# A change to a kernel

A Trainium2 kernel in raw Bass. Each change is traced through the code before it is run; then its result is given, and at the end why.

## The inputs

From the reference program:

~~~python
kernel_name = 'mk_gnn_preln_d2_gnn_r8_2c0e8a'
~~~

The reference program's inputs, by name, type and shape:

~~~text
x: float32 [3750, 256]
src: int32 [63750]
dst: int32 [63750]
edge_type_8: int32 [63750]
L0_gnn_conv_weights: float32 [8, 4, 256, 64]
L0_gnn_attn_l: float32 [8, 4, 64]
L0_gnn_attn_r: float32 [8, 4, 64]
L0_gnn_h_bias: float32 [256]
L1_gnn_W_in: float32 [256, 256]
L1_gnn_b_in: float32 [256]
L1_gnn_W_agg: float32 [3, 256, 256]
L1_gnn_W_self: float32 [3, 256, 256]
L1_gnn_b_hid: float32 [3, 256]
L1_gnn_W_out: float32 [256, 256]
L1_gnn_b_out: float32 [256]
~~~

## The kernel

This version passes the check below. Parts that the changes do not touch are left out, as marked.

~~~python
import concourse.bass as bass
from concourse import mybir
from collections import namedtuple
from contextlib import ExitStack, nullcontext
FP32 = mybir.dt.float32
BF16 = mybir.dt.bfloat16
F16 = mybir.dt.float16
I16 = mybir.dt.int16
I32 = mybir.dt.int32
ALU = mybir.AluOpType
ACT = mybir.ActivationFunctionType
AX = mybir.AxisListType
P = 128
N, E, F, R, H, D = 3750, 63750, 256, 8, 4, 64
# ... lines 15 to 17 left out
NC = 8
# ... lines 19 to 22 left out
U, G = 12, 3
QT = 4
NQT = U // QT
UH = U * H
TB = U * G
ADDED = U
TURNS = -(-E // (P * TB))
TURNS_SORTED = -(-(E + ADDED * N) // (P * TB))
SUBS = TURNS * G
CT, CR = 7, 4
T = CT * P
# ... lines 34 to 40 left out
WK, CQ = 16, 512
NQ = P // WK
NREAL = -(-N // WK)
NTW = NBLK * P // WK
W1, W2 = NREAL - 2 * SUBS, 2
# ... lines 46 to 54 left out
CHUNK_END = (6, 11, 17, 23, 28, 34, 40, SUBS - 1)
RM = H * (2 * U + U + 1)
MW = 3 * P
KB = 5
WLEN = 9600
Build = namedtuple("Build", "free pair evicted")
class Chain:
    def __init__(self, eng, sem, before=0):
        self.eng, self.sem, self.before, self.n = eng, sem, before, 0
    def link(self, ins):
        ins.then_inc(self.sem, 1)
        self.n += 1
        self.eng.wait_ge(self.sem, self.before + self.n)
def gnn_kernel(nc, x, src, dst, etype, conv_w, attn_l, attn_r, h_bias, w_in, b_in, w_agg, w_self,
               b_hid, w_out, b_out, out):
    ctx = ExitStack()
    with ctx:
# ... lines 72 to 74 left out
        def sb(name, shape, dt=FP32):
            return gat.enter_context(nc.sbuf_tensor(name, shape, dt))
# ... lines 77 to 85 left out
        passed = nc.alloc_semaphore("passed")
        s_ga = [nc.alloc_semaphore(f"rows_gathered{g}") for g in range(G * NQT)]
# ... lines 88 to 102 left out
        dst_tab = dram("dst_tab", [CT, P, P], I16)
        mask_tab = dram("mask_tab", [CT, P, MW])
# ... lines 105 to 110 left out
        flags_i = kept("flags_i", [1, 4], I32)
# ... lines 112 to 115 left out
        fidx_i = sb("fidx_i", [P, T + U], I32)
# ... lines 117 to 120 left out
        base_i = sb("base_i", [1, NS], I32)
        idx_ring = sb("idx_ring", [P, TB], I32)
        io_i = sb("io_i", [P, P + 1], I32)
# ... lines 124 to 129 left out
        wlr = sb("wlr", [P, K2, 2 * RH])
        eps_c = sb("eps_c", [P, 1])
        stats = sb("stats", [P, 2, 4, 6])
        mv = sb("mv", [P, 2, 4, 2])
        std = sb("std", [P, 2, 4])
        rstd = sb("rstd", [P, 2, 4])
        small = sb("small", [P, 64])
        turns_i = sb("turns_i", [1, 1], I32)
        cuts_i = sb("cuts_i", [1, NC + 1], I32)
        thr = sb("thr", [1, SUBS])
        win_f = sb("win_f", [P, NWIN])
        rel = sb("rel", [P, 8, DEPTH])
        lo_i = sb("lo_i", [1, NWIN], I32)
        past_i = sb("past_i", [1, NTW + 1], I32)
        code = side[:, 0:512].bitcast(F16).rearrange("p (s n) -> p s n", s=RING)
        other = side[:, 512:2560].bitcast(F16).rearrange("p (s n) -> p s n", s=RING)
        counts = side[:, 2560:3072].bitcast(F16).rearrange("p (s n) -> p s n", s=2)
        held = {}
        def turns_of(eng):
            return eng.value_load(turns_i[0:1, 0:1], min_val=TURNS, max_val=TURNS_SORTED)
        starts_held = []
        def tile_starts(dve, first, many):
# ... lines 152 to 155 left out
            return [dve.snap(r, min_val=0, max_val=T - DEPTH) for r in regs]
        built = Build(*[nc.alloc_semaphore(a) for a in ("pair_free", "pair_ready", "window_evicted")])
        s_rel = nc.alloc_semaphore("codes_shifted")
        s_stored = [nc.alloc_semaphore(f"window_stored{i}") for i in range(2)]
# ... lines 160 to 164 left out
        def window_dve(dve, w, par, k, lo):
            dve.wait_ge(s_rel, w + 1)
            dve.wait_ge(built.free, w * DEPTH + DEPTH)
            for j in range(DEPTH):
                s = par * DEPTH + j
# ... lines 170 to 179 left out
        def window_act(act, w, par, seq, bank):
            act.wait_ge(built.free, w * DEPTH + (DEPTH + RING))
            act.wait_ge(s_stored[par], seq * 16 + 16)
            act.activation(counts[:, par, :], PS[:, bank, :], ACT.Copy).then_inc(built.evicted, 1)
        def window_sp(sp, w, par):
            sp.wait_ge(built.evicted, w + 3)
            if not isinstance(w, int):
                sp.sem_inc(passed, 1)
            sp.dma_start(a_tab[bass.ds(w * P, P), :], counts[:, par, :]).then_inc(s_stored[par], 16)
        def when(eng, flag):
            if flag is None:
                return nullcontext()
            return eng.If(eng.value_load(flags_i[0:1, flag:flag + 1], min_val=0, max_val=1) > 0)
# ... lines 193 to 200 left out
        def wait_past(eng, s, count):
            if not isinstance(count, int) or count > 0:
                eng.wait_ge(s, count)
# ... lines 204 to 218 left out
        with nc.Block() as block:
# ... lines 220 to 240 left out
            def _(pool):
# ... lines 242 to 245 left out
                for a, v in zip((key, dstm, srcr, typr), (N - 1, -1, PADSRC, 0)):
                    pool.memset(a[:, CR:CT, :], float(v)).then_inc(s_tail, 1)
                pool.memset(fidx_i[:, CR * P:T + U], 0).then_inc(s_tail, 1)
                pool.memset(col_t[:, CR * P:T], -1.0).then_inc(s_tail, 1)
                pool.memset(code_t[:, CR * P:T], 0.0).then_inc(s_tail, 1)
                pool.memset(typ_t[:, CR * P:T], 0.0).then_inc(s_tail, 1)
                pool.memset(dstloc[:, CR * P:T], -1.0).then_inc(s_tail, 1)
                at = 0
                for c, end in enumerate(CHUNK_END):
                    pool.memset(thr[0:1, at:end + 1], float(c * CW)).then_inc(s_tail, 1)
                    at = end + 1
                pool.wait_ge(s_tail, 9 + NC)
            @block.vector
            def _(dve):
                for v, buf in zip((N - 1, -1, PADSRC, 0), raw):
                    dve.memset(buf[:, 3:CR, :], v).then_inc(s_pad, 1)
# ... lines 262 to 272 left out
                for buf, to in zip(raw, (key, dstm, srcr, typr)):
                    dve.tensor_copy(to[:, 0:CR, :], buf[:, 0:CR, :]).then_inc(s_cv, 1)
# ... lines 275 to 277 left out
        def tile_ends(flag=None):
            s_fc, s_tp, s_br = sem("ends_picked"), sem("ends_turned"), sem("ends_rowed")
            with nc.Block() as block:
                @block.vector
                def _(dve):
                    with when(dve, flag):
# ... lines 284 to 290 left out
                        dve.sem_inc(passed, 1)
# ... lines 292 to 340 left out
        def sort_edges(flag, key_array, other_array):
# ... lines 342 to 356 left out
            with nc.Block() as block:
# ... lines 358 to 374 left out
                def _(pool):
                    with when(pool, flag):
                        pool.iota(entry_i, pattern=[[1, SW]], base=0, channel_multiplier=SW).then_inc(s_e, 1)
                        with pool.Fori(0, SW // 4) as i:
                            for s in range(4):
                                pool.wait_ge(s_cp, i * 8 + 2 * s + 2)
                                pool.sem_inc(s_is, 1)
# ... lines 382 to 386 left out
                        pool.sem_inc(s_sd, 1)
# ... lines 388 to 396 left out
                def _(dve):
                    with when(dve, flag):
# ... lines 399 to 427 left out
                        dve.sem_inc(passed, 1)
                        with dve.Fori(0, N) as v:
# ... lines 430 to 439 left out
                            dve.sem_inc(passed, 1)
# ... lines 441 to 467 left out
        def tile_tables(c0, c1, flag=None):
            nc_ = c1 - c0
            cut_at = (c1 - c0) * P
            s_f, s_tt, s_te, s_mk, s_ms, s_bb = (sem("rows_made"), sem("rows_turned"), sem("tiles_made"),
# ... lines 472 to 475 left out
            with nc.Block() as block:
                @block.vector
                def _(dve):
                    with when(dve, flag):
# ... lines 480 to 498 left out
                        for i, to in enumerate((typ_t, dstloc, fidx_i, code_t, col_t)):
# ... lines 500 to 504 left out
                            at = c0 * P
                            while at < c1 * P:
# ... lines 507 to 521 left out
                                at = end
                @block.tensor
                def _(pe):
                    with when(pe, flag):
# ... lines 526 to 534 left out
                def _(pool):
                    with when(pool, flag):
                        m = mk_all[:, 0:nc_, :, :]
                        k = scaled[:, 0:nc_, :]
                        c = Chain(pool, s_mk)
# ... lines 540 to 547 left out
                def _(sp):
                    with when(sp, flag):
                        sp.wait_ge(s_mk, 6)
                        sp.dma_start(mask_tab[c0:c1, :, :].rearrange("c p n -> p c n"),
                                     mk_all[:, 0:nc_, :, :].rearrange("p c m j -> p c (m j)")).then_inc(s_ms, 16)
                        sp.dma_start(dst_tab[c0:c1, :, :].rearrange("c p j -> p c j"), dst16[:, 0:nc_, :]
                                     ).then_inc(s_ms, 16)
                        sp.wait_ge(s_ms, 32)
                        sp.sem_inc(passed, 1)
        tile_tables(0, CR)
        tile_tables(CR, CT, 2)
        s_w, s_wc, s_ws, s_ri, s_rw, s_xz = (sem("window_steps"), sem("windows_counted"), sem("window_sums"),
                                             sem("row_masks"), sem("row_masks_stored"), sem("x_zeroed"))
        ended, begun = [stg[:, 1792 + i * CT * NTW:1792 + (i + 1) * CT * NTW].rearrange("p (c w) -> p c w", c=CT)
                        for i in range(2)]
        hi, lo, many, upto, none, over = [stg[0:1, 5200 + 256 * i:5200 + 256 * i + NTW] for i in range(6)]
        csx = stg[0:1, 6800:6800 + NS * (U + 1)].rearrange("p (s t) -> p s t", s=NS)
        cbx = stg[0:1, 7800:7800 + NS * U].rearrange("p (s t) -> p s t", s=NS)
        cnx = work[0:1, 8192:8192 + NS * U].rearrange("p (s t) -> p s t", s=NS)
        subs_of = lambda a: a[0:1, 0:NS * U].rearrange("p (s t) -> p s t", s=NS)
        DUP = 14
        with nc.Block() as block:
            @block.vector
            def _(dve):
                dve.memset(x_all[:, NBLK - 1:32, :], 0.0).then_inc(s_xz, 1)
                c = Chain(dve, s_w)
                starts = win_f[:, 0:NTW].unsqueeze(1).to_broadcast([P, CT, NTW])
                first, last = small[:, 51:51 + CT], small[:, 4:4 + CT]
                c.link(dve.tensor_scalar(last, key[:, :, P - 1], float(NQ), None, ALU.mult))
                c.link(dve.tensor_tensor(ended, last.unsqueeze(2).to_broadcast([P, CT, NTW]), starts, ALU.is_lt))
                c.link(dve.tensor_scalar(first, key[:, :, 0], float(NQ), -float(P), ALU.mult, ALU.add))
                c.link(dve.tensor_tensor(begun, first.unsqueeze(2).to_broadcast([P, CT, NTW]), starts, ALU.is_lt))
                c.link(dve.memset(none, 0.0))
                same_t = stg[0:1, 8704:8704 + 512]
                c.link(dve.memset(small[0:1, 29:31], 0.0))
                at = 0
                while at < T - DUP:
                    size = min(512, T - DUP - at)
                    c.link(dve.tensor_tensor(same_t[:, 0:size], base_r[0:1, at + DUP:at + DUP + size],
                                             base_r[0:1, at:at + size], ALU.is_equal))
                    for k, upper in enumerate((TILES, TILES_SORTED)):
                        size_k = min(size, upper - DUP - at)
                        if size_k > 0:
                            c.link(dve.tensor_reduce(small[0:1, 34:35], same_t[:, 0:size_k], AX.X, ALU.add))
                            c.link(dve.tensor_tensor(small[0:1, 29 + k:30 + k], small[0:1, 29 + k:30 + k],
                                                     small[0:1, 34:35], ALU.add))
                    at += size
                c.link(dve.scalar_tensor_tensor(small[0:1, 29:30], small[0:1, 30:31], small[0:1, 26:27],
                                                small[0:1, 29:30], ALU.mult, ALU.add))
                dve.wait_ge(s_wc, 1)
                c.link(dve.tensor_scalar(hi, PS[0:1, 6, 0:NTW], small[0:1, 27:28], 1.0, ALU.min, ALU.max))
                c.link(dve.scalar_tensor_tensor(lo, hi, -1.0, PS[0:1, 5, 0:NTW], ALU.add, ALU.min))
                c.link(dve.tensor_tensor(many, hi, lo, ALU.subtract))
                c.link(dve.tensor_tensor_scan(upto, many, none, 0.0, ALU.add, ALU.add))
                c.link(dve.tensor_scalar(over, many, float(DEPTH), None, ALU.is_gt))
                c.link(dve.tensor_reduce(small[0:1, 30:31], over, AX.X, ALU.add))
                c.link(dve.tensor_tensor(small[0:1, 29:30], small[0:1, 29:30], small[0:1, 30:31], ALU.add))
                c.link(dve.tensor_scalar(flags_i[0:1, 1:2], small[0:1, 29:30], 0.0, None, ALU.is_gt))
# ... lines 606 to 608 left out
                c.link(dve.tensor_copy(past_i[:, 1:NTW + 1], upto))
                spots = TURNS_SORTED
                row = stg[0:1, 8704:8704 + spots]
                below = stg[0:1, 8768:8768 + (NC - 1) * spots].rearrange("p (c j) -> p c j", c=NC - 1)
                c.link(dve.tensor_copy(row, base_i[0:1, 0:spots * G:G]))
                c.link(dve.tensor_scalar(small[0:1, 36:36 + NC - 1], iota_w[0:1, 1:NC], float(CW), None, ALU.mult))
                c.link(dve.tensor_tensor(
                    below, row.unsqueeze(1).to_broadcast([1, NC - 1, spots]),
                    small[0:1, 36:36 + NC - 1].unsqueeze(2).to_broadcast([1, NC - 1, spots]), ALU.is_lt))
                c.link(dve.tensor_reduce(small[0:1, 44:44 + NC - 1], below, AX.X, ALU.add))
                c.link(dve.tensor_scalar(small[0:1, 26:27], small[0:1, 26:27], float(TURNS), None, ALU.add))
                c.link(dve.tensor_scalar(small[0:1, 44:44 + NC - 1], small[0:1, 44:44 + NC - 1], small[0:1, 26:27],
                                         None, ALU.min))
                c.link(dve.memset(cuts_i[0:1, 0:1], 0))
                c.link(dve.tensor_copy(cuts_i[0:1, 1:NC], small[0:1, 44:44 + NC - 1]))
                c.link(dve.tensor_copy(cuts_i[0:1, NC:NC + 1], turns_i[0:1, 0:1]))
            @block.tensor
            def _(pe):
                pe.wait_ge(s_w, 2)
                for c in range(CT):
                    pe.matmul(PS[0:1, 5, 0:NTW], ones[:, 0:1], ended[:, c, :], start=(c == 0), stop=(c == CT - 1))
                pe.wait_ge(s_w, 4)
                for c in range(CT):
                    mm = pe.matmul(PS[0:1, 6, 0:NTW], ones[:, 0:1], begun[:, c, :], start=(c == 0),
                                   stop=(c == CT - 1))
# ... lines 634 to 652 left out
            def _(sp):
# ... lines 654 to 665 left out
                at = 0
                for a, n in ((csx, U + 1), (cbx, U), (cnx, U)):
                    for h in range(H):
                        sp.dma_start(rm_tab[:, at:at + n].unsqueeze(0), a).then_inc(s_rw, 16)
                        at += n
                sp.wait_ge(s_rw, 16 * 3 * H)
# ... lines 672 to 674 left out
        def ln_stats(dve, rows, c, slot, stats_done, var_ready):
# ... lines 676 to 678 left out
            dve.sem_inc(passed, 1)
# ... lines 680 to 692 left out
        with nc.Block() as block:
            @block.vector
            def _(dve):
# ... lines 696 to 702 left out
                def step(c, slot, first, last):
                    if not last:
                        ln_stats(dve, x_rows(c + 1), c + 1, 1 - slot, s_bs, s_vr)
                    if not first:
                        wait_past(dve, s_tp, c - 1)
                    ln_finish(dve, x_rows(c), c, slot, s_sd, s_rs, s_hn, hN[:, slot, :, :])
                    if not isinstance(c, int) or c > 1:
                        keep(c - 2, slot)
# ... lines 711 to 732 left out
            def _(act):
# ... lines 734 to 736 left out
                def step(c, slot, first, last):
                    if not last:
                        roots(c + 1, 1 - slot)
                    act.wait_ge(s_tp, c + 1)
                    if not first:
                        wait_past(act, s_el, c - 1)
                    act.sem_inc(passed, 1)
                    banks = PS[:, 2 * slot:2 * slot + 2, :]
                    act.activation(hTs[:, slot, :, :], banks, ACT.Relu).then_inc(s_ht, 1)
                    act.activation(hT[:, :, bass.ds(c * CW, CW)], banks, ACT.Relu).then_inc(s_ht, 1)
# ... lines 747 to 749 left out
            def _(pe):
# ... lines 751 to 759 left out
                def step(c, slot, first, last):
                    pe.wait_ge(s_hn, c * 4 + 4)
                    if not first:
                        wait_past(pe, s_ht, 2 * (c - 1))
                    for b in range(4):
                        for k in range(K2):
                            mm = pe.transpose(PS[:, 2 * slot + k, b * P:(b + 1) * P],
                                              hN[:, slot, b, k * P:(k + 1) * P], ident[:, :])
                    mm.then_inc(s_tp, 1)
                    if not first:
                        halves(c - 1, 1 - slot)
# ... lines 771 to 773 left out
            def _(sp):
# ... lines 775 to 781 left out
                sp.wait_ge(s_et, 16 * NC)
# ... lines 783 to 823 left out
        by_head = lambda a: a.rearrange("p (h t) -> p h t", h=H)
# ... lines 825 to 828 left out
        (s_ix, s_gat, s_sa, s_sd, s_oh, s_db, s_ew, s_oT, s_er, s_sel, s_mk, s_c1, s_v, s_c2, s_r, s_c3, s_cd, s_c4,
# ... lines 830 to 839 left out
        def settle(eng, i):
            if not isinstance(i, int):
                eng.sem_inc(passed, 1)
        def num(i, j, per, plus):
            return i * (G * per) + (j * per + plus)
        def after(i, j, d):
            return i + (j + d) // G, (j + d) % G
        def window_no(i, j, k):
            return num(i, j, W2, W1 + k)
        def window_pair(i, j, k):
            return (W1 + k) % 2, num(i, j, 1, (W1 + k) // 2)
        def inside(i, j):
            return not isinstance(i, int) or i * G + j < SUBS
        X1_STEPS = 5
        s_xl = [sem(f"x_loaded{i}") for i in range(2)]
        def chunk(eng, c, turn):
            past, upto = [eng.value_load(cuts_i[0:1, c + j:c + j + 1], min_val=0, max_val=TURNS_SORTED) for j in range(2)]
            with eng.If(upto - past > 0):
                with eng.Fori(past, upto) as i:
                    turn(i)
            return upto
# ... lines 861 to 883 stand in the diff
                for slot in range(2):
                    pool.wait_ge(s_fs[slot], 16 * 2 * NBLK)
                pool.wait_ge(s_pr, 16)
                def gather(s, sem_, idx):
# ... lines 888 to 913 stand in the diff
                for slot in range(2):
                    act.sem_inc(s_stored[slot], 16)
                w = 0
                for b in range(NBLK):
                    for cc in range(4):
# ... lines 919 to 924 left out
                        act.copy(fout[:, slot, :, F:FE],
                                 elr[:, b, 0, 2 * cc * H:(2 * cc + 2) * H].rearrange("p (r h) -> p r h", r=2)
# ... lines 927 to 933 left out
                def weigh(i, j):
# ... lines 935 to 937 left out
                    act.activation(fac[:, 0:H], fac_x[:, 0:H], ACT.Exp).then_inc(s_fx, 1)
                def scale(i, j, q, half):
                    for u in range(half * QT // 2, (half + 1) * QT // 2):
                        s = j * U + q * QT + u
                        for h in range(H):
# ... lines 943 to 946 left out
                def index(i, j, q):
                    act.wait_ge(s_gat, num(i, j, NQT, q + 1 + NQT))
                    act.sem_inc(passed, 1)
                    t = (j * NQT + q) * QT
                    act.copy(idx_ring[:, t:t + QT], fidx_i[:, bass.ds(num(i, j, U, G * U + q * QT), QT)]).then_inc(s_ix, 1)
# ... lines 952 to 955 left out
                def step(i, j, last=False):
                    nxt = after(i, j, 1)
                    for half in range(2):
                        scale(i, j, 2, half)
                    if not isinstance(i, int):
                        for q in range(NQT):
                            index(i, j, q)
                    if not last:
                        act.wait_ge(s_rs, num(i, j, 2, 2))
                        weigh(*nxt)
                    keep(i, j)
                    for k in range(W2):
                        if not last:
                            if k == 0:
                                act.wait_ge(s_ex, num(*nxt, 1, 2))
                            scale(*nxt, 1, k)
                        window_act(act, window_no(i, j, k), *window_pair(i, j, k), BBS[0])
# ... lines 973 to 989 left out
                def part(c):
                    first = c == 0
                    if not first:
                        turned(c - 1)
                    if c < NC:
# ... lines 995 to 1004 stand in the diff
                        scale(0, 0, 1, half)
                walk(act, step, part, begin)
            @block.tensor
            def _(pe):
# ... lines 1009 to 1022 left out
                def er_of(i, j):
                    pe.wait_ge(s_oT, num(i, j, 1, 1))
                    pe.wait_ge(s_ew, num(i, j, 16, 16))
                    pe.wait_ge(s_sel, num(i, j, 1, 1))
                    settle(pe, i)
# ... lines 1028 to 1060 left out
                def quarter_sum(i, j, q):
                    pe.wait_ge(s_oh, num(i, j, NQT, q + 1))
                    if q:
                        pe.wait_ge(s_sa, num(i, j, NQT - 1, q))
# ... lines 1065 to 1073 left out
                    mm.then_inc(s_gat, 1)
                def step(i, j, last=False):
                    nxt, then = after(i, j, 1), after(i, j, 2)
                    if not last:
                        turn_scores(*nxt)
                    quarter_sum(i, j, 0)
                    if not last:
                        turn_ends(*nxt)
                    quarter_sum(i, j, 1)
                    if not last:
                        turn_carries(*nxt)
                    old_row(i, j)
                    quarter_sum(i, j, 2)
                    pe.wait_ge(s_rs, num(i, j, 2, 2))
                    settle(pe, i)
                    pe.matmul(PS[0:1, OUTS[j], 0:EXT], ones[0:1, 0:1], carried[:, 0:EXT], start=False, stop=True,
                              skip_group_check=True).then_inc(s_grp, 1)
                    if not last:
                        turn_back(*nxt)
                    if inside(*then):
                        er_of(*then)
                    for k in range(W2):
                        w = window_no(i, j, k)
                        window_pe(pe, w, window_pair(i, j, k)[0], BBS[0], w + 2)
                def part(c):
                    if c == 0:
                        return
                    d = c - 1
                    pe.wait_ge(s_hn, 4 * d + 4)
                    pe.wait_ge(s_tb, d + 1)
                    for b in range(4):
                        for k in range(K2):
                            mm = pe.transpose(BOUND[:, k, b * P:(b + 1) * P], hn[:, b, k * P:(k + 1) * P], ident[:, :])
                    mm.then_inc(s_t2, 1)
                    pe.wait_ge(s_ht, d + 1)
                    pe.wait_ge(s_w, 16 * 4)
                    for f in range(K2):
                        for k in range(K2):
                            mm = pe.matmul(BOUND[:, f, :], win[:, k, f * P:(f + 1) * P], k2(mid)[:, k, :],
                                           start=(k == 0), stop=(k == K2 - 1))
                    mm.then_inc(s_wi, 1)
                    pe.wait_ge(s_h0, 4 * d + 4)
                    for b in range(4):
                        for k in range(K2):
                            mm = pe.matmul(BOUND[:, b // 2, (b % 2) * F:(b % 2 + 1) * F],
# ... lines 1119 to 1125 stand in the diff
                    turn_ends(0, 0)
                    turn_carries(0, 0).then_inc(s_cd, 1)
                    turn_back(0, 0)
                pe.wait_ge(s_fe, 2 * 4 * NBLK)
                walk(pe, step, part, begin)
            @block.vector
            def _(dve):
# ... lines 1133 to 1139 left out
                dve.sem_inc(built.free, RING)
                dve.sem_inc(built.pair, 1)
                dve.sem_inc(built.evicted, 2)
                dve.sem_inc(s_gat, NQT)
                for s in (s_er, s_sel, s_ex, s_grp):
                    dve.sem_inc(s, 1)
                dve.sem_inc(s_ev, G)
                dve.sem_inc(s_in, 1)
# ... lines 1148 to 1156 left out
                def make_turned(i, j):
                    dve.wait_ge(s_db, num(i, j, 16, 16))
# ... lines 1159 to 1174 left out
                def score(i, j):
                    for q in range(NQT):
                        dve.wait_ge(s_ga[j * NQT + q], i * (16 * QT) + 16 * QT)
# ... lines 1178 to 1183 left out
                def scan(i, j):
                    dve.wait_ge(s_v, num(i, j, 1, 1))
                    dve.wait_ge(s_mk, num(i, j, 80, 80))
# ... lines 1187 to 1207 left out
                def bring(i, j):
                    dve.wait_ge(s_fx, num(i, j, 1, 1))
                    dve.wait_ge(s_grp, num(i, j, 1, 1))
                    dve.tensor_tensor(carried[:, 0:F].rearrange("p (h d) -> p h d", h=H),
                                      ROW_PS[:, 0:F].rearrange("p (h d) -> p h d", h=H),
                                      fac[:, 0:H].unsqueeze(2).to_broadcast([1, H, D]), ALU.mult).then_inc(s_rs, 1)
                    dve.tensor_tensor(carried[:, F:EXT], ROW_PS[:, F:EXT], fac[:, 0:H], ALU.mult).then_inc(s_rs, 1)
# ... lines 1215 to 1223 left out
                def onehots(i, j, q):
                    dve.wait_ge(s_gat, num(i, j, NQT, q + 1))
# ... lines 1226 to 1235 left out
                def step(i, j, last=False):
                    nxt, then = after(i, j, 1), after(i, j, 2)
                    if not isinstance(i, int):
                        dve.tensor_copy(dcol[:, j:j + 1], dsel[:, bass.ds(num(i, j, 1, 0), 1)]).then_inc(s_dc, 1)
                    if not last:
                        score(*nxt)
                    onehots(i, j, NQT - 1)
                    if not last:
                        scan(*nxt)
                    if inside(*then):
                        make_turned(*then)
                    w = window_no(i, j, 0)
                    los = tile_starts(dve, w, W2)
                    shift_codes(dve, w, los)
                    if not last:
                        carry(*nxt)
                        onehots(*nxt, 0)
                        shift(*nxt, now=(i, j))
                        onehots(*nxt, 1)
                    else:
                        dve.wait_ge(s_cd, num(*nxt, 1, 1))
                        bring(i, j)
                    window_dve(dve, w, window_pair(i, j, 0)[0], 0, los[0])
                    if not last:
                        scale(*nxt)
                    window_dve(dve, window_no(i, j, 1), window_pair(i, j, 1)[0], 1, los[1])
                    if inside(*then):
                        select(*then)
                def part(c):
                    if c == NC:
                        return
                    xc = xb[c % 2]
                    dve.wait_ge(s_xl[c % 2], 32 * (c // 2) + 32)
                    dve.wait_ge(s_hl, 16 * c + 16)
                    k = Chain(dve, s_x1, X1_STEPS * c)
                    k.link(dve.tensor_scalar(rden[:, :, :], hin[:, :, F:EXT], 0.5, None, ALU.max))
                    k.link(dve.reciprocal(rden[:, :, :], rden[:, :, :]))
                    heads = hin[:, :, 0:F].rearrange("p b (h d) -> p b h d", h=H)
                    k.link(dve.tensor_tensor(heads, heads, rden[:, :, 0:H].unsqueeze(3).to_broadcast([P, 4, H, D]), ALU.mult))
                    k.link(dve.tensor_tensor(b4(xc), b4(xc), hb_b[:, :].unsqueeze(1).to_broadcast([P, 4, F]), ALU.add))
                    k.link(dve.tensor_tensor(b4(xc), b4(xc), hin[:, :, 0:F], ALU.add))
                    rows = lambda b: b4(xc)[:, b, :]
                    ln_stats(dve, rows, c, 0, s_bs, s_vr)
                    wait_past(dve, s_t2, c)
                    ln_finish(dve, rows, c, 0, s_sd2, s_rs2, s_hn, hn)
# ... lines 1281 to 1287 stand in the diff
                    score(0, 0)
                    scan(0, 0)
                    carry(0, 0, first=True)
                    shift(0, 0)
                    onehots(0, 0, 0)
                    onehots(0, 0, 1)
                    scale(0, 0)
                walk(dve, step, part, begin)
            @block.sync
            def _(sp):
# ... lines 1298 to 1300 left out
                sp.dma_start(a_tab[NREAL * P:NTW * P, :].rearrange("(w p) c -> p w c", p=P),
                             outs[:, 0:1, 0:CQ // 2].bitcast(F16).to_broadcast([P, NTW - NREAL, CQ])).then_inc(s_hz, 16)
                sp.dma_start(feat_tab[PADSRC * R:PADSRC * R + 1, :], pad_row[:, :]).then_inc(s_pr, 16)
                def load_x(c):
                    xc = b4(xb[c % 2])
                    if c == NC - 1:
# ... lines 1307 to 1313 left out
                for w in range(W1):
                    window_sp(sp, w, w % 2)
                sp.wait_ge(s_hz, 32)
                sp.sem_inc(s_hs, 16 * G)
                sp.sem_inc(s_tb, 1)
                sp.sem_inc(s_st, 16)
# ... lines 1320 to 1323 left out
                def load_dst(i, j):
                    wait_past(sp, s_oT, num(i, j, 1, 0))
                    settle(sp, i)
                    sp.dma_start(dst_b, dst_tab.rearrange("(o c) p j -> o (c p j)", o=1)[
                        :, bass.ds(num(i, j, U * P, 0), U * P)].to_broadcast([P, U * P])).then_inc(s_db, 16)
                def load_er(i, j):
                    sp.wait_ge(s_er, num(i, j, 1, 1))
                    settle(sp, i)
                    sp.dma_start(er_win[:, :], er_tab[bass.ds(base_of(i, j), P), :]).then_inc(s_ew, 16)
                def load_masks(i, j):
                    wait_past(sp, s_c4, num(i, j, 1, 0))
                    settle(sp, i)
                    rows = mask_tab.rearrange("c p n -> (c p) n")
                    for h in range(H):
                        sp.dma_start(mk[h * U:(h + 1) * U, :], rows[bass.ds(num(i, j, U, 0), U), :]).then_inc(s_mk, 16)
                    sp.dma_start(rm[:, :], rm_tab[bass.ds(num(i, j, 1, 0), 1), :]).then_inc(s_mk, 16)
                def store_group(i, j):
                    sp.wait_ge(s_ev, num(i, j, 1, 4))
                    settle(sp, i)
                    sp.wait_ge(s_hs, num(i, j, 16, 16 * G))
                    settle(sp, i)
                    sp.dma_start(h_tab[bass.ds(base_of(i, j), P), :], outs[:, j, :]).then_inc(s_hs, 16)
                def store_windows(i, j):
                    for k in range(W2):
                        window_sp(sp, window_no(i, j, k), window_pair(i, j, k)[0])
                def load_h(c, stores):
                    sp.wait_ge(s_hs, stores)
                    settle(sp, stores)
                    wait_past(sp, s_x1, X1_STEPS * c)
                    sp.dma_start(hin[:, :, :], h_rows[c, :, :, :]).then_inc(s_hl, 16)
                def store_part(c):
                    if c < NC:
                        sp.wait_ge(s_xb, c + 1)
                        sp.dma_start(x1_rows[c, :, :, :], b4(xb[c % 2])).then_inc(s_sx, 16)
                    if c > 0:
                        sp.wait_ge(s_tb, c + 1)
                        sp.dma_start(y_rows[c - 1, :, :, :], b4(mid)).then_inc(s_st, 16)
                def reload(c):
                    if c + 2 < NC:
                        sp.wait_ge(s_sx, 16 * c + 16)
                        load_x(c + 2)
                def finished():
                    sp.wait_ge(s_sx, 16 * NC)
                    sp.wait_ge(s_st, 16 * NC + 16)
                load_masks(0, 0)
# ... lines 1369 to 1371 left out
                for to, w in ((wag, w_agg), (wse, w_self)):
                    sp.dma_start(to.rearrange("p l k n -> p (l k) n"),
                                 w.rearrange("l (k p) n -> p (l k) n", p=P)).then_inc(s_w, 16)
                for j in range(2):
# ... lines 1376 to 1429 stand in the diff
        REAL = NTW
        past_held = {}
        def pairs_of(eng, w):
            if eng.engine not in past_held:
                past_held[eng.engine] = [eng.alloc_register(f"pairs{j}") for j in range(2)]
            eng.load(past_held[eng.engine], past_i[0:1, bass.ds(w, 2)])
            return [eng.snap(eng.snap(r) & 2047, min_val=0, max_val=T + NTW) for r in past_held[eng.engine]]
        def ring_slot(buf, p):
            return buf[:, bass.ds(p & (RING - 1), 1), :].rearrange("p o n -> p (o n)")
        with nc.Block() as block:
            @block.vector
            def _(dve):
                with when(dve, 1):
                    dve.sem_inc(s_rt, 1)
                    dve.sem_inc(again.free, RING)
                    dve.sem_inc(again.evicted, 1)
                    with dve.Fori(0, REAL) as w:
                        first, upto = pairs_of(dve, w)
                        lo = dve.value_load(lo_i[0:1, bass.ds(w, 1)], min_val=0, max_val=T - 1)
                        with dve.Fori(first, upto) as p:
                            t = (p - first + lo).with_bounds(min_val=0, max_val=T - 1)
# ... lines 1451 to 1460 left out
            def _(pe):
                with when(pe, 1):
                    with pe.Fori(0, REAL) as w:
                        first, upto = pairs_of(pe, w)
# ... lines 1465 to 1474 left out
                        pe.sem_inc(passed, 1)
            @block.scalar
            def _(act):
                with when(act, 1):
                    with act.Fori(0, REAL) as w:
                        upto = pairs_of(act, w)[1]
                        act.wait_ge(again.free, upto + RING)
# ... lines 1482 to 1484 left out
            def _(sp):
                with when(sp, 1):
                    sp.sem_inc(s_as, 16)
                    sp.sem_inc(s_rs, 16)
# ... lines 1489 to 1526 left out
        with nc.Block() as block:
            @block.sync
            def _(sp):
# ... lines 1530 to 1547 left out
                sp.sem_inc(s_rf, 1)
                sp.sem_inc(s_rg, 1)
                for ug in range(NU):
# ... lines 1551 to 1562 left out
                    with sp.If(flag > 0):
                        with sp.Fori(0, NBLK) as kb:
                            sp.wait_ge(s_rf, kb + (NBLK * ug + 1))
                            if ug < NQ:
                                sp.sem_inc(passed, 1)
# ... lines 1568 to 1570 left out
            def _(act):
                for j in range(PARTS):
                    act.wait_ge(s_yl[j % 2], 16 * (j // 2) + 16)
                    part = y_sb[0][:, j * KB:(j + 1) * KB, :, :]
                    act.activation(part[:, :, 0, :], rows_in[:, j % 2, :, :], ACT.Copy).then_inc(s_yh, 1)
                    act.wait_ge(s_yr, j + 1)
                    act.activation(part[:, :, 1, :], rows_in[:, j % 2, :, :], ACT.Copy).then_inc(s_ym, 1)
                for ug in range(NU):
# ... lines 1579 to 1590 left out
                    else:
                        act.wait_ge(s_tf, ug + 1)
                        last = rows_in[:, u % 2, :, :]
# ... lines 1594 to 1596 left out
                        else:
                            act.dma_start(out[u * CQ:u * CQ + P, :], last[:, 0, :]).then_inc(s_ot[u % 2], 16)
                            act.dma_start(out[u * CQ + P:N, :], last[0:N - u * CQ - P, 1, :]).then_inc(s_ot[u % 2], 16)
# ... lines 1600 to 1676 left out
            def _(dve):
                flag = dve.value_load(flags_i[0:1, 1:2], min_val=0, max_val=1)
                def count_part(ug, part):
# ... lines 1680 to 1687 left out
                    if part:
                        add = dve.tensor_tensor(dsum[:, 0:n], dsum[:, 0:n], dpart[:, 0:n], ALU.add)
                        add.then_inc(s_rv, 1)
                        dve.wait_ge(s_rv, ug * (PARTS + 1) + part)
                    if part == PARTS - 1:
                        with dve.If(flag > 0):
                            with dve.Fori(0, NBLK) as kb:
                                dve.wait_ge(s_rl, kb * 16 + (NBLK * ug * 16 + 16))
                                dve.sem_inc(passed, 1)
                                dve.tensor_tensor(dsum[:, 0:n], dsum[:, 0:n], r_sb[:, 0:n], ALU.add).then_inc(s_rg, 1)
                                dve.wait_ge(s_rg, kb + (NBLK * ug + 2))
                                dve.sem_inc(passed, 1)
                        dve.sem_inc(s_da, 1)
                for j in range(PARTS):
                    part = y_sb[0][:, j * KB:(j + 1) * KB, :, :]
                    raw = rows_in[:, j % 2, :, :]
                    dve.wait_ge(s_yh, j + 1)
                    dve.tensor_tensor(raw, raw, part[:, :, 0, :], ALU.subtract).then_inc(s_yr, 1)
                    dve.wait_ge(s_ym, j + 1)
                    dve.tensor_tensor(part[:, :, 2, :], raw, part[:, :, 1, :], ALU.subtract).then_inc(s_y0, 1)
# ... lines 1708 to 1758 left out
~~~

## The check

Each version is built for the chip and then run in the instruction-level simulator with its race detector on. The run must end, and the outputs must be finite and agree with the reference within bounds. A version can fail by a data race, a semaphore race, a deadlock, NaN or inf, wrong values, a read of memory that it has not written, or a refusal by the build. The simulator fills memory that was never written with NaN and refuses most reads of bytes that still belong to an earlier tile.

## Change 1, to the kernel above

~~~diff
--- before.py
+++ after.py
@@ -861,23 +861,14 @@
         def at(s):
             return s // G, s % G
         def walk(eng, step, part, begin):
-            with when(eng, 3):
-                begin(False)
-                for s in range(SUBS):
-                    step(s // G, s % G, last=(s == SUBS - 1))
-                    if s - 1 in CHUNK_END:
-                        part(CHUNK_END.index(s - 1))
-                part(NC - 1)
-                part(NC)
-            with when(eng, 2):
-                def turn(i):
-                    for j in range(G):
-                        step(i, j)
-                begin(True)
-                for c in range(NC):
-                    chunk(eng, c, turn)
-                    part(c)
-                part(NC)
+            def turn(i):
+                for j in range(G):
+                    step(i, j)
+            begin()
+            for c in range(NC):
+                chunk(eng, c, turn)
+                part(c)
+            part(NC)
         with nc.Block() as block:
             @block.gpsimd
             def _(pool):
@@ -888,26 +879,17 @@
                     pool.indirect_dma_start(
                         out=ring[:, s, 0:FE], out_offset=None, in_=feat_tab[:, :],
                         in_offset=bass.IndirectOffsetOnAxis(ap=idx, axis=0)).then_inc(sem_, 16)
-                with when(pool, 3):
-                    for s in range(SUBS):
-                        i, j = at(s)
-                        for q in range(NQT):
-                            if s >= G:
-                                pool.wait_ge(s_gat, num(i, j, NQT, q + 1 - (G - 1) * NQT))
-                            for u in range(q * QT, (q + 1) * QT):
-                                gather(j * U + u, s_ga[j * NQT + q], fidx_i[:, s * U + u:s * U + u + 1])
-                with when(pool, 2):
-                    n = turns_of(pool)
-                    def gathers(i, j):
-                        for q in range(NQT):
-                            pool.wait_ge(s_ix, num(i, j, NQT, q + 1))
-                            settle(pool, i)
-                            for u in range(j * U + q * QT, j * U + (q + 1) * QT):
-                                gather(u, s_ga[j * NQT + q], idx_ring[:, u:u + 1])
-                    with pool.Fori(0, n) as i:
-                        for j in range(G):
-                            gathers(i, j)
-                    gathers(n, 0)
+                n = turns_of(pool)
+                def gathers(i, j):
+                    for q in range(NQT):
+                        pool.wait_ge(s_ix, num(i, j, NQT, q + 1))
+                        settle(pool, i)
+                        for u in range(j * U + q * QT, j * U + (q + 1) * QT):
+                            gather(u, s_ga[j * NQT + q], idx_ring[:, u:u + 1])
+                with pool.Fori(0, n) as i:
+                    for j in range(G):
+                        gathers(i, j)
+                gathers(n, 0)
             @block.scalar
             def _(act):
                 act.wait_ge(s_in, 7)
@@ -995,10 +977,9 @@
                         root(c)
                     if not first:
                         rest(c - 1)
-                def begin(dynamic):
-                    if dynamic:
-                        for q in range(G * NQT):
-                            act.copy(idx_ring[:, q * QT:(q + 1) * QT], fidx_i[:, q * QT:(q + 1) * QT]).then_inc(s_ix, 1)
+                def begin():
+                    for q in range(G * NQT):
+                        act.copy(idx_ring[:, q * QT:(q + 1) * QT], fidx_i[:, q * QT:(q + 1) * QT]).then_inc(s_ix, 1)
                     weigh(0, 0)
                     act.wait_ge(s_ex, 2)
                     for half in range(2):
@@ -1119,7 +1100,7 @@
                                            k2(h0)[:, k, b * P:(b + 1) * P], wag[:, 0, k, :],
                                            start=(k == 0), stop=(k == K2 - 1))
                     mm.then_inc(s_t3, 1)
-                def begin(dynamic):
+                def begin():
                     er_of(0, 0)
                     er_of(0, 1)
                     turn_scores(0, 0)
@@ -1281,7 +1262,7 @@
                     dve.wait_ge(s_hn, 4 * c + 4)
                     dve.tensor_tensor(b4(xc), b4(xc), bout_b[:, :].unsqueeze(1).to_broadcast([P, 4, F]), ALU.add
                                       ).then_inc(s_xb, 1)
-                def begin(dynamic):
+                def begin():
                     for v in range(2):
                         make_turned(0, v)
                         select(0, v)
@@ -1376,54 +1357,27 @@
                     load_dst(0, j)
                     load_er(0, j)
                 load_masks(0, 1)
-                with when(sp, 3):
-                    for s in range(SUBS):
-                        i, j = at(s)
-                        if s - 1 in CHUNK_END:
-                            load_h(CHUNK_END.index(s - 1), 16 * (s + G))
-                        if s + 2 < SUBS:
-                            load_dst(*at(s + 2))
-                        if s + 2 < SUBS:
-                            load_masks(*at(s + 2))
+                n = turns_of(sp)
+                def turn(i):
+                    for j in range(G):
+                        load_dst(*after(i, j, 2))
+                        load_er(*after(i, j, 2))
+                        load_masks(*after(i, j, 2))
                         store_group(i, j)
-                        if s + 2 < SUBS:
-                            load_er(*at(s + 2))
-                        if s - 3 in CHUNK_END:
-                            store_part(CHUNK_END.index(s - 3))
-                        if s - 4 in CHUNK_END:
-                            reload(CHUNK_END.index(s - 4))
                         store_windows(i, j)
-                    load_h(NC - 1, 16 * (SUBS + G))
-                    for c in range(NC + 1):
-                        if c == NC or CHUNK_END[c] + 3 >= SUBS:
-                            store_part(c)
-                        elif CHUNK_END[c] + 4 >= SUBS:
-                            reload(c)
-                    finished()
-                    for par in range(2):
-                        sp.wait_ge(s_stored[par], 16 + 16 * ((NREAL + 1 - par) // 2))
-                with when(sp, 2):
-                    n = turns_of(sp)
-                    def turn(i):
-                        for j in range(G):
-                            load_dst(*after(i, j, 2))
-                            load_er(*after(i, j, 2))
-                            load_masks(*after(i, j, 2))
-                            store_group(i, j)
-                            store_windows(i, j)
-                    for c in range(NC):
-                        upto = chunk(sp, c, turn)
-                        load_h(c, upto * (16 * G) + 16 * G)
-                        store_part(c)
-                        reload(c)
-                    store_part(NC)
-                    finished()
-                    for par in range(2):
-                        sp.wait_ge(s_stored[par], n * (16 * G) + (16 + 16 * ((W1 + 1 - par) // 2)))
-                        sp.sem_inc(passed, 1)
-                    for s, per in ((s_mk, 16 * (H + 1)), (s_db, 16), (s_ew, 16)):
-                        sp.wait_ge(s, n * (G * per) + 2 * per)
-                        sp.sem_inc(passed, 1)
+                for c in range(NC):
+                    upto = chunk(sp, c, turn)
+                    load_h(c, upto * (16 * G) + 16 * G)
+                    store_part(c)
+                    reload(c)
+                store_part(NC)
+                finished()
+                for par in range(2):
+                    sp.wait_ge(s_stored[par], n * (16 * G) + (16 + 16 * ((W1 + 1 - par) // 2)))
+                    sp.sem_inc(passed, 1)
+                for s, per in ((s_mk, 16 * (H + 1)), (s_db, 16), (s_ew, 16)):
+                    sp.wait_ge(s, n * (G * per) + 2 * per)
+                    sp.sem_inc(passed, 1)
         end_phase()
         again = Build(*[sem(a) for a in ("pair_free", "pair_ready", "window_evicted")])
         s_rt, s_as, s_rs = sem("rest_taken"), sem("counts_stored"), sem("rest_stored")
~~~

### Trace

1. Hunks in order.
- `walk`: the `when(eng, 3)` static branch goes; the `when(eng, 2)` loop over `chunk(eng, c, turn)` runs unconditionally on ScalarE, TensorE and VectorE.
- Pool: the static gathers from `fidx_i` go; gathers through `idx_ring`, gated by `s_ix`, run always.
- ScalarE `begin`: the nine copies into `idx_ring` run always. TensorE and VectorE `begin`: only the parameter goes.
- SP: the static schedule goes; the `turn(i)` loop, with loads two groups ahead and final waits on `s_stored`, `s_mk`, `s_db`, `s_ew`, runs always.
- No buffer shape, PSUM bank or semaphore allocation alters.

2. Constants. `P * TB` = 128 * 36 = 4608. `TURNS` = ceil(63750/4608) = 14, `SUBS` = 42. `TURNS_SORTED` = ceil(108750/4608) = 24. `CR * P` = 512 tiles and `T` = 896. Input that the kernel does not sort uses 14 * 36 = 504 tiles; the sorted, padded form uses 864.

3. Trip counts on an input that formerly took branch 3. Do `turns_i` and `cuts_i` exist there? The `cuts_i` writes stand in a block with no `when`. `small[26]` gets `+ float(TURNS)`, the cuts are clamped by `ALU.min`, and `cuts_i[NC]` copies `turns_i`. With `turns_i` = 14 the chunks together run i = 0..13 once each on every engine. An empty chunk is skipped by `eng.If(upto - past > 0)`, alike on every engine. The lines that write `turns_i` are left out, but `turns_of` bounds it by 14 and 24. The loop count is sound.

4. Index ring. `begin` gives `s_ix` 9. Each ScalarE turn runs `index` nine times, +9. Pool at i = 0, j = 0, q = 0 waits for 1; at i = 13, j = 2, q = 2 it waits for 13*9 + 6 + 3 = 126 = 9 + 13*9. After the loop `gathers(14, 0)` waits for up to 129, and turn 13 takes the counter to 135. No deadlock. The overwrite of a ring slot waits on `s_gat`: for (0, 0, 0) the threshold is 0 + 1 + 3 = 4, which is the initial `NQT` = 3 plus the first quarter sum. The gathers into that slot have then been consumed, so their index reads are over.

5. Range of `fidx_i`. The last copy, i = 13, j = 2, q = 2, starts at num(13, 2, 12, 36 + 8) = 468 + 24 + 44 = 536 and ends at 540. Columns from 512 up hold zeros from `pool.memset(fidx_i[:, CR * P:T + U], 0)`. These gathers read valid feature row 0. This read has a writer on either input.

6. Windows. `NREAL` = 235 and `W1` = 235 - 84 = 151. The loop makes 14*3*2 = 84 more, reaching 235. For par = 0 the final wait is 14*48 + 16 + 16*76 = 1904. Stores on parity 0 are windows 0,2,..,150 (76) plus one per group (42): 118*16 = 1888, plus the initial 16 = 1904. For par = 1: 672 + 16 + 16*75 = 1888, with 75 + 42 = 117 stores, 1872 + 16. Both close exactly.

7. End waits. `s_db` has two preloads and 42 loads: 44*16 = 704 = 14*48 + 32. `s_mk` needs 14*3*80 + 160 = 3520 = 44*80, with H + 1 = 5 DMAs each. `s_ew` is 704 likewise. For `load_h`, upto*48 + 48 equals the initial 48 plus 3 stores per turn. The removed static waits belonged to removed transfers, and these replace them.

8. Addresses of the look-ahead. The deleted static code guarded it with `if s + 2 < SUBS`; its last load was for group 41, tiles 492..503, all below 512. The loop has no guard. At i = 0, j = 0, `after` gives (0, 2), tiles 24..35. At i = 7, j = 1 it gives (8, 0), tiles 288..299. At i = 13, j = 1 it gives (14, 0), tiles 504..515. At i = 13, j = 2 it gives (14, 1), tiles 516..527. Who writes tiles 512 and beyond in `dst_tab` and `mask_tab`?

9. The writers are `sp.dma_start(mask_tab[c0:c1, ...])` and `sp.dma_start(dst_tab[c0:c1, ...])` inside `with when(sp, flag)`. `tile_tables(0, CR)` covers tiles 0..511 unconditionally. `tile_tables(CR, CT, 2)` covers 512..895 only when flag 2 is set. The Pool memsets fill the SBUF tails of `fidx_i`, `col_t`, `code_t`, `typ_t` and `dstloc`; none fills these two DRAM tables. With flag 2 clear, `load_dst(14, 0)` reads four tiles never written and `load_dst(14, 1)` reads twelve. `load_masks(14, 0)` reads rows 504..515 of `mask_tab`, with 512..515 unwritten.

10. Do the bytes reach compute? At i = 13, j = 2, `step` has `last=False`, so VectorE runs `scan(14, 0)` after waiting for `s_mk` of num(14, 0, 80, 80) = 3440, met by that mask load. `select` and `make_turned` on (14, 0) run at step (13, 1), and `make_turned` waits on the `s_db` of that load. The unwritten data is therefore waited for and passed into the compute stage. No printed line limits the width for the last group. If bytes got past the read itself, the float masks would put NaN into the working rows.

11. Is flag 2 clear on the drawn input? The lines setting flags 2 and 3 are left out, and so is the drawing of the edges. `CHUNK_END` = (6, 11, 17, 23, 28, 34, 40, ...) tracks (c + 1)*512/3750*41.5 = 5.7, 11.3, 17.0, 22.7, 28.3, 34.0, 39.7: the spacing for destination-ordered edges of even degree. `thr` has one threshold per static group, consistent with testing for branch 3. Such a specialised branch suggests the drawn input takes it. If instead flag 2 is set, the tables are filled through 895. With 24 turns the furthest read is (24, 1), tiles 876..887, which is written, and the version behaves as the old branch 2. This is the main uncertainty.

12. DRAM order of the other reads. `er_tab` and `rm_tab` use `base_of` and NS entries, whose definitions are partly left out; nothing printed shows a missing entry. The look-ahead on `dst_tab` is met first, at turn 13, j = 1.

13. Forecast: no count mismatch was found, so a hang is unlikely. The leading fault is the read of `dst_tab` and `mask_tab` tiles 512..527, whose only printed writer is still gated by flag 2 while the loop reading them no longer is. NaN during the scan would be a later view of the same fault. The expected first failure is a read of never-written memory, conditional on the drawn input having flag 2 clear.

Verdict before the run: it reads memory that it has not written, or goes out of bounds (chance of passing: 27 in 100).

### Result

The version read memory that it had not written, or went out of bounds.

~~~text
RuntimeError: Attempt to read data for DRAM tensor dst_tab accessed memory that's partially uninitialized
~~~

## Trying a fix

Steps 8 and 9 found it: with flag 2 clear, the unguarded `load_dst(14, 0)` meets `dst_tab` tiles 512 to 515, hence "partially uninitialized". A repair can supply tail tables whenever the loop runs; the always-filled padding arrays allow this for `dst_tab` and `mask_tab` together.

~~~diff
--- before.py
+++ after.py
@@ -556,5 +556,5 @@
                         sp.sem_inc(passed, 1)
         tile_tables(0, CR)
-        tile_tables(CR, CT, 2)
+        tile_tables(CR, CT)
         s_w, s_wc, s_ws, s_ri, s_rw, s_xz = (sem("window_steps"), sem("windows_counted"), sem("window_sums"),
                                              sem("row_masks"), sem("row_masks_stored"), sem("x_zeroed"))
~~~

Tiles 512 to 895 of both tables now get a writer on every input, from tails of `key` and `dstm` that Pool always fills. Loop and semaphore counts stay as traced. The left-out lines of `tile_tables` likely accept padding as in the sorted case. The remaining risk is a second unwritten read, perhaps through `base_of(14, 0)`, or a race in a loop the drawn input had not run before. Chance of passing: 77 in 100.

The patched version passed the check.

The run confirms that the patch cures the reported read and that no second fault stops this input; the patched version was not run on a chip. The dynamic loop stays as the change wanted. Given up is the skipping of the upper tables when flag 2 is clear. That the left-out builder lines accept padding was a guess, and the pass on this input supports it. `mask_tab` needs no separate repair.

## Why change 1 failed

The deciding rule, that a version can fail by a read of memory that it has not written, comes from the check. Before the change the dynamic branch and the builder of its upper tables shared one flag, and the static branch stopped at `if s + 2 < SUBS`.

On a chip (not run) the loads would bring stale DRAM bytes, and `make_turned` and `scan` would take them in for group (14, 0). Whether they could reach a stored result depends on left-out lines, so harm is unclear.

The trace in hindsight. The cause was reached. Steps 8 and 9 decided it, by setting the unguarded look-ahead against a writer still gated by flag 2. The recounts hold: 504 and 864 tiles, 1904 and 1888 for `s_stored`, 3440 and 3520 for `s_mk`, and 876 to 887 as the furthest tiles at 24 turns. Step 11 guessed from `CHUNK_END` that the drawn input leaves flag 2 clear, since the lines that set the flags are left out; the message settles that doubt. The matching `mask_tab` gap named in step 9 was not reported, because `load_dst` comes first; the patched version fills both tables. Step 10's path from unwritten bytes into compute remains not run.

To carry over. When a loop that ran under a flag is made unconditional, list every table it reads, including its look-ahead past the last trip, and check that every entry it can reach is still written on every input. A builder that alone writes such an entry must lose the same flag, or the entry must get another writer on every input, or the read must be guarded.
